# Pacing of the Pool engine's indirect row gathers and scatters with periodic filler memsets

A Trainium2 kernel in raw Bass, reviewed for correctness before it was run.

## The reference

~~~python
import numpy as np
import jax
import jax.numpy as jnp
def _softmax(x, axis=-1):
    return jax.nn.softmax(x, axis=axis)
def _gelu(x):
    return jax.nn.gelu(x, approximate=True)
def _silu(x):
    return jax.nn.silu(x)
def _sigmoid(x):
    return jax.nn.sigmoid(x)
def _layernorm(x, axis=-1, eps=1e-05):
    m = jnp.mean(x, axis=axis, keepdims=True)
    v = jnp.var(x, axis=axis, keepdims=True)
    return (x - m) / jnp.sqrt(v + eps)
def _scatter_add(tgt, idx, src, axis=0):
    return tgt.at[idx].add(src)
def _segment_sum(src, seg, n):
    return jax.ops.segment_sum(src, seg, n)
kernel_name = 'mk_macaron_d2_jaxref_r8_398cfe'
def setup_inputs(seed: int=0):
    np.random.seed(seed)
    _w = jnp.asarray
    def _L0_attn_setup():
        import jax, jax.numpy as jnp
        import numpy as np
        B, S, D = (4, 256, 128)
        def _wkv(k, v, time_decay, u):
            w = -jnp.exp(time_decay)
            b, s, d = k.shape
            aa = jnp.zeros((b, d), k.dtype)
            bb = jnp.zeros((b, d), k.dtype)
            pp = jnp.full((b, d), -1e+30, k.dtype)
            def step(carry, kv):
                aa, bb, pp = carry
                kk, vv = kv
                ww = u + kk
                p = jnp.maximum(pp, ww)
                e1 = jnp.exp(pp - p)
                e2 = jnp.exp(ww - p)
                out = (e1 * aa + e2 * vv) / (e1 * bb + e2)
                ww2 = w + pp
                p2 = jnp.maximum(ww2, kk)
                e1b = jnp.exp(ww2 - p2)
                e2b = jnp.exp(kk - p2)
                return ((e1b * aa + e2b * vv, e1b * bb + e2b, p2), out)
            _, outs = jax.lax.scan(step, (aa, bb, pp), (k.transpose(1, 0, 2), v.transpose(1, 0, 2)))
            return outs.transpose(1, 0, 2)
        key = jax.random.key(seed)
        ks = jax.random.split(key, 10)
        s = 0.02
        return {'x': jax.random.normal(ks[0], (B, S, D), jnp.float32), 'time_mix_k': jax.random.uniform(ks[1], (1, 1, D), jnp.float32), 'time_mix_v': jax.random.uniform(ks[2], (1, 1, D), jnp.float32), 'time_mix_r': jax.random.uniform(ks[3], (1, 1, D), jnp.float32), 'time_decay': jax.random.normal(ks[4], (D,), jnp.float32) * 0.1, 'time_first': jax.random.normal(ks[5], (D,), jnp.float32) * 0.1, 'Wk': jax.random.normal(ks[6], (D, D), jnp.float32) * s, 'Wv': jax.random.normal(ks[7], (D, D), jnp.float32) * s, 'Wr': jax.random.normal(ks[8], (D, D), jnp.float32) * s, 'Wo': jax.random.normal(ks[9], (D, D), jnp.float32) * s}
    _L0_attn_in = _L0_attn_setup()
    def _L0_ffn_setup():
        import jax, jax.numpy as jnp
        import numpy as np
        D, F, E, K = (128, 344, 8, 2)
        key = jax.random.key(seed)
        k0, k1, k2, k3, k4 = jax.random.split(key, 5)
        s = 0.02
        x = jax.random.normal(k0, (2, 64, D), jnp.float32)
        Ws = jax.random.normal(k1, (D, E), jnp.float32) * s
        bs = jnp.zeros((E,), jnp.float32)
        Wg = jax.random.normal(k2, (E, D, F), jnp.float32) * s
        Wu = jax.random.normal(k3, (E, D, F), jnp.float32) * s
        Wd = jax.random.normal(k4, (E, F, D), jnp.float32) * s
        return {'x': x, 'Ws': Ws, 'bs': bs, 'Wg': Wg, 'Wu': Wu, 'Wd': Wd}
    _L0_ffn_in = _L0_ffn_setup()
    def _L1_attn_setup():
        import jax, jax.numpy as jnp
        import numpy as np
        EMBED_DIM = 128
        NUM_HEADS = 16
        HEAD_DIM = EMBED_DIM // NUM_HEADS
        SCALING = HEAD_DIM ** (-0.5)
        EPS = 1e-05
        def _rope(seq_len):
            inv_freq = 1.0 / 10000.0 ** (jnp.arange(0, HEAD_DIM, 2, dtype=jnp.float32) / HEAD_DIM)
            freqs = jnp.arange(seq_len, dtype=jnp.float32)[:, None] * inv_freq[None, :]
            emb = jnp.concatenate([freqs, freqs], axis=-1)
            return (jnp.cos(emb), jnp.sin(emb))
        def _rotate(x, cos, sin):
            d = x.shape[-1]
            x1, x2 = (x[..., :d // 2], x[..., d // 2:])
            rotated = jnp.concatenate([-x2, x1], axis=-1)
            return x * cos + rotated * sin
        key = jax.random.key(seed)
        ks = jax.random.split(key, 6)
        B, S, D = (2, 256, EMBED_DIM)
        scale = D ** (-0.5)
        return {'x': jax.random.normal(ks[0], (B, S, D), jnp.float32), 'Wq': jax.random.normal(ks[1], (D, D), jnp.float32) * scale, 'Wk': jax.random.normal(ks[2], (D, D), jnp.float32) * scale, 'Wv': jax.random.normal(ks[3], (D, D), jnp.float32) * scale, 'Wg': jax.random.normal(ks[4], (D, D), jnp.float32) * scale, 'Wo': jax.random.normal(ks[5], (D, D), jnp.float32) * scale, 'gn_w': jnp.ones((D,), jnp.float32), 'gn_b': jnp.zeros((D,), jnp.float32)}
    _L1_attn_in = _L1_attn_setup()
    def _L1_ffn_setup():
        import jax, jax.numpy as jnp
        import numpy as np
        B, T, D, E, H, K = (2, 256, 128, 8, 512, 2)
        key = jax.random.key(seed)
        ks = jax.random.split(key, 8)
        s = 0.02
        return {'x': jax.random.normal(ks[0], (B, T, D), jnp.float32), 'rw1': jax.random.normal(ks[1], (D, D), jnp.float32) * s, 'rb1': jnp.zeros((D,), jnp.float32), 'rw2': jax.random.normal(ks[2], (D, E), jnp.float32) * s, 'rb2': jnp.zeros((E,), jnp.float32), 'we1': jax.random.normal(ks[3], (E, D, H), jnp.float32) * s, 'be1': jnp.zeros((E, H), jnp.float32), 'we2': jax.random.normal(ks[4], (E, H, D), jnp.float32) * s, 'be2': jnp.zeros((E, D), jnp.float32)}
    _L1_ffn_in = _L1_ffn_setup()
    _d = {'L0_attn_x': _L0_attn_in['x'], 'L0_attn_time_mix_k': _L0_attn_in['time_mix_k'], 'L0_attn_time_mix_v': _L0_attn_in['time_mix_v'], 'L0_attn_time_mix_r': _L0_attn_in['time_mix_r'], 'L0_attn_time_decay': _L0_attn_in['time_decay'], 'L0_attn_time_first': _L0_attn_in['time_first'], 'L0_attn_Wk': _L0_attn_in['Wk'], 'L0_attn_Wv': _L0_attn_in['Wv'], 'L0_attn_Wr': _L0_attn_in['Wr'], 'L0_attn_Wo': _L0_attn_in['Wo'], 'L0_ffn_Ws': _L0_ffn_in['Ws'], 'L0_ffn_bs': _L0_ffn_in['bs'], 'L0_ffn_Wg': _L0_ffn_in['Wg'], 'L0_ffn_Wu': _L0_ffn_in['Wu'], 'L0_ffn_Wd': _L0_ffn_in['Wd'], 'L1_attn_Wq': _L1_attn_in['Wq'], 'L1_attn_Wk': _L1_attn_in['Wk'], 'L1_attn_Wv': _L1_attn_in['Wv'], 'L1_attn_Wg': _L1_attn_in['Wg'], 'L1_attn_Wo': _L1_attn_in['Wo'], 'L1_attn_gn_w': _L1_attn_in['gn_w'], 'L1_attn_gn_b': _L1_attn_in['gn_b'], 'L1_ffn_rw1': _L1_ffn_in['rw1'], 'L1_ffn_rb1': _L1_ffn_in['rb1'], 'L1_ffn_rw2': _L1_ffn_in['rw2'], 'L1_ffn_rb2': _L1_ffn_in['rb2'], 'L1_ffn_we1': _L1_ffn_in['we1'], 'L1_ffn_be1': _L1_ffn_in['be1'], 'L1_ffn_we2': _L1_ffn_in['we2'], 'L1_ffn_be2': _L1_ffn_in['be2']}
    _x0 = _d['L0_attn_x']
    _d['L0_attn_x'] = jax.random.normal(jax.random.fold_in(jax.random.key(seed), 1), (2, 1024, 128), dtype=_x0.dtype)
    del _x0
    return _d
def reference(L0_attn_x, L0_attn_time_mix_k, L0_attn_time_mix_v, L0_attn_time_mix_r, L0_attn_time_decay, L0_attn_time_first, L0_attn_Wk, L0_attn_Wv, L0_attn_Wr, L0_attn_Wo, L0_ffn_Ws, L0_ffn_bs, L0_ffn_Wg, L0_ffn_Wu, L0_ffn_Wd, L1_attn_Wq, L1_attn_Wk, L1_attn_Wv, L1_attn_Wg, L1_attn_Wo, L1_attn_gn_w, L1_attn_gn_b, L1_ffn_rw1, L1_ffn_rb1, L1_ffn_rw2, L1_ffn_rb2, L1_ffn_we1, L1_ffn_be1, L1_ffn_we2, L1_ffn_be2):
    def _L0_attn_ref(x, time_mix_k, time_mix_v, time_mix_r, time_decay, time_first, Wk, Wv, Wr, Wo):
        import jax, jax.numpy as jnp
        import numpy as np
        B, S, D = (4, 256, 128)
        def _wkv(k, v, time_decay, u):
            w = -jnp.exp(time_decay)
            b, s, d = k.shape
            aa = jnp.zeros((b, d), k.dtype)
            bb = jnp.zeros((b, d), k.dtype)
            pp = jnp.full((b, d), -1e+30, k.dtype)
            def step(carry, kv):
                aa, bb, pp = carry
                kk, vv = kv
                ww = u + kk
                p = jnp.maximum(pp, ww)
                e1 = jnp.exp(pp - p)
                e2 = jnp.exp(ww - p)
                out = (e1 * aa + e2 * vv) / (e1 * bb + e2)
                ww2 = w + pp
                p2 = jnp.maximum(ww2, kk)
                e1b = jnp.exp(ww2 - p2)
                e2b = jnp.exp(kk - p2)
                return ((e1b * aa + e2b * vv, e1b * bb + e2b, p2), out)
            _, outs = jax.lax.scan(step, (aa, bb, pp), (k.transpose(1, 0, 2), v.transpose(1, 0, 2)))
            return outs.transpose(1, 0, 2)
        shifted = jnp.concatenate([jnp.zeros_like(x[:, :1, :]), x[:, :-1, :]], axis=1)
        xk = x * time_mix_k + shifted * (1.0 - time_mix_k)
        xv = x * time_mix_v + shifted * (1.0 - time_mix_v)
        xr = x * time_mix_r + shifted * (1.0 - time_mix_r)
        k = jnp.einsum('bsd,ed->bse', xk, Wk)
        v = jnp.einsum('bsd,ed->bse', xv, Wv)
        r = jax.nn.sigmoid(jnp.einsum('bsd,ed->bse', xr, Wr))
        wkv = _wkv(k, v, time_decay, time_first)
        out = jnp.einsum('bsd,ed->bse', r * wkv, Wo)
        return out
    def _L0_ffn_ref(x, Ws, bs, Wg, Wu, Wd):
        import jax, jax.numpy as jnp
        import numpy as np
        D, F, E, K = (128, 344, 8, 2)
        b, n, d = x.shape
        xt = x.reshape(-1, d)
        logits = xt @ Ws + bs
        topk_w, topk_idx = jax.lax.top_k(logits, K)
        topk_w = jax.nn.softmax(topk_w, axis=-1)
        combine = jnp.sum(jax.nn.one_hot(topk_idx, E, dtype=xt.dtype) * topk_w[..., None], axis=1)
        g = jnp.einsum('td,edf->tef', xt, Wg)
        u = jnp.einsum('td,edf->tef', xt, Wu)
        h = jax.nn.silu(g) * u
        y = jnp.einsum('tef,efd->ted', h, Wd)
        out = jnp.einsum('ted,te->td', y, combine)
        return out.reshape(b, n, d)
    def _L1_attn_ref(x, Wq, Wk, Wv, Wg, Wo, gn_w, gn_b):
        import jax, jax.numpy as jnp
        import numpy as np
        EMBED_DIM = 128
        NUM_HEADS = 16
        HEAD_DIM = EMBED_DIM // NUM_HEADS
        SCALING = HEAD_DIM ** (-0.5)
        EPS = 1e-05
        def _rope(seq_len):
            inv_freq = 1.0 / 10000.0 ** (jnp.arange(0, HEAD_DIM, 2, dtype=jnp.float32) / HEAD_DIM)
            freqs = jnp.arange(seq_len, dtype=jnp.float32)[:, None] * inv_freq[None, :]
            emb = jnp.concatenate([freqs, freqs], axis=-1)
            return (jnp.cos(emb), jnp.sin(emb))
        def _rotate(x, cos, sin):
            d = x.shape[-1]
            x1, x2 = (x[..., :d // 2], x[..., d // 2:])
            rotated = jnp.concatenate([-x2, x1], axis=-1)
            return x * cos + rotated * sin
        B, S, D = x.shape
        H, Dh = (NUM_HEADS, HEAD_DIM)
        def split_heads(t):
            return t.reshape(B, S, H, Dh).transpose(0, 2, 1, 3)
        q = split_heads(x @ Wq.T)
        k = split_heads(x @ Wk.T)
        v = split_heads(x @ Wv.T)
        cos, sin = _rope(S)
        q = _rotate(q, cos, sin)
        k = _rotate(k, cos, sin)
        retention = jnp.einsum('bhsd,bhtd->bhst', q, k) * SCALING
        gammas = 1.0 - 2.0 ** (-5.0 - jnp.arange(H, dtype=jnp.float32))
        diff = jnp.arange(S)[:, None] - jnp.arange(S)[None, :]
        causal = diff >= 0
        decay = jnp.where(causal, gammas[:, None, None] ** jnp.maximum(diff, 0).astype(jnp.float32), 0.0)
        retention = retention * decay[None]
        out = jnp.einsum('bhst,bhtd->bhsd', retention, v)
        out = out.transpose(0, 2, 1, 3).reshape(B * S, H, Dh)
        mean = out.mean(axis=-1, keepdims=True)
        var = out.var(axis=-1, keepdims=True)
        out = (out - mean) * jax.lax.rsqrt(var + EPS)
        out = out * gn_w.reshape(H, Dh) + gn_b.reshape(H, Dh)
        out = out.reshape(B, S, D)
        gate = jax.nn.silu(x @ Wg.T)
        return gate * out @ Wo.T
    def _L1_ffn_ref(x, rw1, rb1, rw2, rb2, we1, be1, we2, be2):
        import jax, jax.numpy as jnp
        import numpy as np
        B, T, D, E, H, K = (2, 256, 128, 8, 512, 2)
        b, t, d = x.shape
        xt = x.reshape(b * t, d)
        n = xt.shape[0]
        logits = jax.nn.silu(xt @ rw1 + rb1) @ rw2 + rb2
        _, idx = jax.lax.top_k(logits, K)
        mask = jnp.zeros((n, E), bool).at[jnp.arange(n)[:, None], idx].set(True)
        w = jax.nn.softmax(jnp.where(mask, logits, -jnp.inf), axis=1)
        h = jax.nn.silu(jnp.einsum('nd,edh->enh', xt, we1) + be1[:, None, :])
        eo = jnp.einsum('enh,ehd->end', h, we2) + be2[:, None, :]
        y = xt + jnp.einsum('ne,end->nd', w, eo)
        return y.reshape(b, t, d)
    x = L0_attn_x
    x = x + 0.5 * _L0_ffn_ref(_layernorm(x, axis=-1), L0_ffn_Ws, L0_ffn_bs, L0_ffn_Wg, L0_ffn_Wu, L0_ffn_Wd)
    x = x + _L0_attn_ref(_layernorm(x, axis=-1), L0_attn_time_mix_k, L0_attn_time_mix_v, L0_attn_time_mix_r, L0_attn_time_decay, L0_attn_time_first, L0_attn_Wk, L0_attn_Wv, L0_attn_Wr, L0_attn_Wo)
    x = x + 0.5 * _L0_ffn_ref(_layernorm(x, axis=-1), L0_ffn_Ws, L0_ffn_bs, L0_ffn_Wg, L0_ffn_Wu, L0_ffn_Wd)
    x = x + 0.5 * _L1_ffn_ref(_layernorm(x, axis=-1), L1_ffn_rw1, L1_ffn_rb1, L1_ffn_rw2, L1_ffn_rb2, L1_ffn_we1, L1_ffn_be1, L1_ffn_we2, L1_ffn_be2)
    x = x + _L1_attn_ref(_layernorm(x, axis=-1), L1_attn_Wq, L1_attn_Wk, L1_attn_Wv, L1_attn_Wg, L1_attn_Wo, L1_attn_gn_w, L1_attn_gn_b)
    x = x + 0.5 * _L1_ffn_ref(_layernorm(x, axis=-1), L1_ffn_rw1, L1_ffn_rb1, L1_ffn_rw2, L1_ffn_rb2, L1_ffn_we1, L1_ffn_be1, L1_ffn_we2, L1_ffn_be2)
    return x
_drawn_inputs = setup_inputs
def setup_inputs(seed=0):
    import zlib
    import numpy as np
    out = dict(_drawn_inputs(seed))
    spreads = {'L0_ffn_bs': (0.0, 0.8),
     'L1_attn_gn_w': (1.0, 0.2),
     'L1_attn_gn_b': (0.0, 0.589),
     'L1_ffn_rb1': (0.0, 2.0),
     'L1_ffn_rb2': (0.0, 0.8),
     'L1_ffn_be1': (0.0, 0.8),
     'L1_ffn_be2': (0.0, 0.398)}
    factors = {'L0_attn_time_mix_k': 8.0,
     'L0_attn_time_mix_v': 8.0,
     'L0_attn_time_mix_r': 8.0,
     'L0_attn_time_decay': 8.0,
     'L0_attn_time_first': 8.0,
     'L0_attn_Wk': 8.0,
     'L0_attn_Wv': 3.358,
     'L0_attn_Wr': 8.0,
     'L0_attn_Wo': 3.443,
     'L0_ffn_Ws': 8.0,
     'L0_ffn_Wg': 6.939,
     'L0_ffn_Wu': 6.83,
     'L0_ffn_Wd': 6.838,
     'L1_ffn_rw1': 8.0,
     'L1_ffn_rw2': 8.0,
     'L1_ffn_we1': 4.761}
    for name, (base, spread) in spreads.items():
        noise = np.random.default_rng([zlib.crc32(name.encode()), seed]).standard_normal(out[name].shape)
        drawn = base * np.exp(spread * noise) if base else spread * noise
        out[name] = jnp.asarray(drawn.astype(out[name].dtype))
    for name, factor in factors.items():
        out[name] = (out[name] * factor).astype(out[name].dtype)
    return out
~~~

## The kernel before

This version passed the check below.

Parts that the change does not touch are left out, as marked.

~~~python
from contextlib import ExitStack
import numpy as np
import concourse.bass as bass
from concourse import mybir
F32 = mybir.dt.float32
BF16 = mybir.dt.bfloat16
F16 = mybir.dt.float16
I32 = mybir.dt.int32
I16 = mybir.dt.int16
ALU = mybir.AluOpType
ACT = mybir.ActivationFunctionType
AX = mybir.AxisListType
P = 128
NB, S = 2, 1024
NT = S // P
HALF = 512
NH = S // HALF
HT = HALF // P
E, K = 8, 2
F0, F1 = 344, 512
CH = [-(-F0 // P), -(-F1 // P)]
WD = [2 * F0, F1]
UP = [F0 + CH[0] * P, F1]
WIDE = [WD[k] + CH[k] * P for k in range(2)]
KIND = {0: 0, 2: 0, 3: 1, 5: 1}
CALL = {0: 0, 2: 1, 3: 0, 5: 1}
SUB = {0: 0, 2: 1, 3: 2, 5: 3}
GRP = 4
TILES = K * S // P + E - 1
NG = -(-TILES // GRP)
NSB = GRP * NG
NPAIR = -(-TILES // 2)
GROUPS = [1, 1, 2] + [GRP] * ((TILES - 4) // GRP) + [(TILES - 4) % GRP] * ((TILES - 4) % GRP > 0)
GSTART = [sum(GROUPS[:g]) for g in range(len(GROUPS))]
NGR = len(GROUPS)
GROUP_OF = [g for g, n in enumerate(GROUPS) for _ in range(n)]
RING = 8
ROUND23 = 65536.0
WHOLE = float(1 << 23)
UP_TO_WHOLE = (P - 1) / (2 * P)
PASSES = [(0, 0), (0, 1), (2, 0), (2, 1), (3, 0), (3, 1), (5, 0), (5, 1)]
FIRST1 = PASSES.index((3, 0))
H, DH = 16, 8
NCH = S // P
EPS = 1e-5
RSQRT_MAGIC = float(0x5F3759DF)
BELOW = -3.0e38
MIX, DECAY, FIRST, RB1 = 0, 3, 4, 5
WS = 6
BS = WS + 2 * E
NCOL = BS + 2 * E
K_ID, K_BLOCK, K_GQ, K_GK = (P * i for i in range(4))
K_TIE = 4 * P
K_SEG = K_TIE + E * E
K_ONE = K_SEG + E * NT
K_J = K_ONE + E
K_QMASK = K_J + NSB
K_G128 = K_QMASK + 4
K_QUAD = K_G128 + 1
K_PART = K_QUAD + 4
NCONST = K_PART + 3
B_TRI, B_ONE, B_SEL = 0, P, 2 * P
NBC = B_SEL + E * P
M_MIX, M_O, M_QK, M_V, M_G, M_RO, M_R1 = 0, 3 * P, 4 * P, 8 * P, 9 * P, 10 * P, 11 * P
NSQ = 12 * P
NBIAS = F1 + P
T_OUT = 0
T_V = DH * (P + 1)
T_VAR = T_V + DH * P
T_BACK = T_VAR + (2 * NCH - 1) * H
T_ROPE = T_BACK + NCH * P
T_WIDE = T_ROPE + 2 * S
T_RAW = T_WIDE + 2 * S
NRET = T_RAW + 2 * NCH * DH
TURNS = {
    "pe":
        "b c b2 a b7 e b2 e a e a c3 e a d2 a c a c a2 c2 d c e c a2 d2 a e a2 c d a2 d a c a d a d a e a2 d a4 d a3 d2 "
        "c a2 d2 a e a2 d e a2 c d a c a d a c d e a5 d2 a3 d2 a2 e a d c d c a2 d e a4 d e c a2 d a3 d a d a b e b6 a "
        "b5 a2 d2 c a b3 a b a b d a e d a d a2 d a2 b a d a e b a b d a2 d a2 e d a b a d a b a2 d a2 d a d a2 d b4 a2 "
        "b d b4 d b2 e a e a3 e d a2 d a2 c e c5 d a c2 a c4 e c2 a2 d a d2 a c a c2 a d a c a2 e a c d e a d a c a d "
        "a2 d a d c a3 c d a2 d a2 d e a2 d a c2 a c2 a d c5 d a3 d a c a d c a2 d2 e a d e a2 e a d a3 d a e a d a2 d "
        "a2 d a2 d a e a2 d b d b2 a b2 a d b4 a b2 a d e a3 e b d2 a3 b a2 d a e a d a d a2 e a d e a2 d2 a3 e a2 d2 "
        "a3 d a d a2 d e a d2 a2 d2 a2 d2 e b a d2 a e a c a c2 d c2 b c2 d c2 a e a c d2 c a e d a d c a d a d a c b a "
        "d a d a d a e d2 a e a e d2 a d a d a d2 e b a3 d2 e a d a2 d a b4 d b4 d b2 e b2 d b2 a b2 e b4 a2 d b2 a b3 "
        "e b d b4 a d b4 a b4 d b d b a b6 d a d b a2 b3 d2 b a d a d b2 d b13 c10 b c2 b c4 e c4 e a e a c d c e c4 d "
        "a c2 a c5 d c a c4 d e c a c3 a c4 d2 a2 c4 d2 c a d e a d c a c a c2 d a e d a d a d c2 a c3 d c5 d c a d a d "
        "a c d2 e c a2 e2 a d2 e a d a2 d a d e d a d a d a e a d a2 d3 e a2 d a d2 e a d a d a d2 a2 d a e a d a d2 a "
        "d2 a d",
    "dve":
        "b a b d b4 e b8 d e c b5 g b2 c2 g c7 b c2 a c2 a3 c3 a c a c a3 c f a2 c a14 b2 a b3 a b2 a b3 a b5 a2 b a b5 "
        "a b2 a b2 a b2 a b2 a b a b a b a b3 a b5 a b3 a b a b4 a2 b4 c b3 c8 a c2 a c a c4 a2 b c4 a c2 a c2 a c3 a "
        "c3 a c a c a c a c3 a c4 a c4 a c a c4 a2 c3 a c4 a6 b2 a b3 a b a b2 a b4 a b2 f b a2 b3 a b a b a b2 a7 c b "
        "a b a2 c21 b c f b24 c b2 c b18 c b25 c b c b c8 b c5 b3 c2 b c3 b2 c45 b c8 b c2 b c3 b2 c b2 c b c b2 c b c5 "
        "b c3 b c",
    "act":
        "b d b3 e b f b2 a b d e d c a d e c d c2 e a c2 a d c f e d a f a e a d g a d2 a f d2 a f d h a d a2 e d a f a "
        "c g d f d2 a f e a c d2 a f d c e a2 f e c d a2 d3 f a c a f e a f d c d a e d f a g a d g e a d2 a f c d a d "
        "c b5 e b a f a d f c d a d b2 a f d2 e a2 d a f d a e d b d f b a3 d f a d e a d f d a f b a d b2 a b3 f2 d2 "
        "e2 a d a e d a d c2 f a e c3 b d2 c d a2 d f a c e f a c a d a c d e d2 f a2 d f c d e f a d a d a d a f a d a "
        "c3 d f c2 e c a d f a2 d f d a2 f d f e d2 e2 a3 d2 f a d e a d2 f a d a e a f b a b d2 f b2 a b4 a d2 f e a e "
        "d f a2 d a b d2 f e c a d a e d a f e d a f d2 a d a2 f d e d a d f a d f e a d a f d a d h f a d a h a d f d "
        "a d e d a d c f a c4 e f a d c2 a c d f a e d2 a2 f d a e d2 f a b d a b a d2 f a2 d f b a e a e f d2 h f a2 d "
        "e d f a2 e f d2 a d a d f a e d2 a b a b3 a f b2 d c b d2 a e f b2 a2 e d f a d2 a f d a d e a d f a2 d a f b2 "
        "d2 f a2 f a f b8 c6 d c2 d e2 d a2 e d2 a2 d f e a f d a d b d e a d a d f c2 d f a2 e d f d a3 d3 f a e a c2 "
        "f c d c3 a c2 d f d a3 f a f d2 e a2 d3 e2 a d e f a d a f d2 f a e a d f d a3 d2 e c f a2 d f d a e d a d a "
        "f2 a d a d2 f a d a d e a f d2 a e a d2 f a2 f a f a f",
    "pool":
        "b a h b c e a h d c13 e3 c2 e c3 e c3 e2 c e c e2 g a e3 d2 e a e2 a d e f e6 d8 f d2 f d2 f d f d f d2 f d f "
        "d2 f3 d f13 c11 e c e c4 e c4 e7 c3 e10 d4 e d e2 d5 f d4 f2 d f d2 f2 d f d2 f d f2 d f d c4 f c f c f c f4 c "
        "f5 c5 e c3 e c5 e2 c2 e11 d2 e d2 e4 d e3 d8 g d f d2 f d3 f d2 f d f6 d f13 c8 e c2 e c4 e c2 e c e2 c e c e3 "
        "c4 e10 d9 e d3 f e d2 e f d2 f2 d2 f d3 f2 d f d f15",
    "sp":
        "a2 c a b c3 b c6 b c2 a3 d a c a2 b6 a6 c2 b6 a4 b4 a2 b e b a3 d2 a b4 d e2 d e2",
}
def weave(turns, *programs):
    for turn in turns.split():
        for _ in range(int(turn[1:] or 1)):
            next(programs["abcdefghijkl".index(turn[0])], None)
    assert not any(next(program, True) is None for program in programs)
class Steps:
    def __init__(self, sem, names):
        self.sem, self.names = sem, list(names)
    def done(self, rnd, name):
        return rnd * len(self.names) + (self.names.index(name) + 1)
def heads(ap, *sizes):
    if len(sizes) == 2:
        return ap.rearrange("p (a b) -> p a b", a=sizes[0])
    return ap.rearrange("p (a b c) -> p a b c", a=sizes[0], b=sizes[1])
def build_block(nc, x_in, w0_in, w1_in, cols_in, sq_in, gn_in, const_in, bconst_in, bias_in, rope_in, decay_in, out):
    ctx = ExitStack()
    with ctx:
        def sb(name, shape, dt=F32):
            return ctx.enter_context(nc.sbuf_tensor(name, shape, dt))
        def sem(name):
            return ctx.enter_context(nc.semaphore(name))
        xn_dram = [[nc.dram_tensor(f"tokens_in{k}_{b}", [S, P], F32).ap() for b in range(NB)] for k in range(2)]
        ys_dram = [nc.dram_tensor(f"tokens_out{b}", [K * S + TILES * P, P], F32).ap() for b in range(NB)]
        x = sb("x", [P, NB * NT, P])
        w_all = [sb(f"w{k}", [P, E * WIDE[k]]) for k in range(2)]
        colv = sb("colv", [P, NCOL])
        sq = sb("sq", [P, NSQ])
        const = sb("const", [P, NCONST])
        bconst = sb("bconst", [P, NBC], BF16)
        btri = sb("btri", [P, P], BF16)
        bparts = sb("bparts", [P, P], BF16)
        bias_raw = sb("bias_raw", [P, P])
        bias_part = sb("bias_part", [P, P], BF16)
        less_last = sb("less_last", [P, P])
        ones = sb("ones", [P, NT])
        gn = sb("gn", [P, 2])
        scale = sb("scale", [P, 3])
        gam = sb("gam", [P, 4, H])
        gamma = sb("gamma", [P, 1])
        stripes = sb("stripes", [P, H + NCH])
        stats = sb("stats", [P, NB, NT, 6])
        mv = sb("mv", [P, NB, NT, 2])
        root = sb("root", [P, NB, 4, NT])
        xn = sb("xn", [P, NB, NT, P])
        xnT = sb("xnT", [P, NB, 1 + S])
        zT = sb("zT", [P, NB, S])
        lg = sb("lg", [P, NB, 2, NT * E])
        top = sb("top", [P, NB, 2, NT])
        is_top = sb("is_top", [P, NB, NT * E])
        so_far = sb("so_far", [P, NB, NT * E])
        pick = sb("pick", [P, NB, K, NT * E])
        sel = sb("sel", [P, NB, NT * E], BF16)
        carry = sb("carry", [P, NB, NT * E], BF16)
        gap = sb("gap", [P, NB, 2, NT])
        tiles = sb("tiles", [P, NB, 3, E])
        slot = sb("slot", [P, NB, NT * E])
        mine = sb("mine", [P, NB, K, NT * E])
        pos = sb("pos", [P, NB, K * NT])
        ended = sb("ended", [P, NB, NSB, E])
        owner = sb("owner", [P, NB, NSB])
        cw = sb("cw", [P, NB, K, NT])
        low_bits = sb("low_bits", [P, NB, K * NT], I16)
        high_bits = sb("high_bits", [P, NB, K * NT], I16)
        in_tile = sb("in_tile", [P, NB, NSB, K * NT], F16)
        row_of = sb("row_of", [P, NB, NSB], I32)
        idx_in = sb("idx_in", [P, NB, NSB], I32)
        idx_out = sb("idx_out", [P, NB, NSB], I32)
        iota = sb("iota", [P, P])
        token_id = sb("token_id", [P, K * NT])
        spare_row = sb("spare_row", [P, NSB])
        token_half = sb("token_half", [P, K * NT], F16)
        row_key = sb("row_key", [P, P, NT], I16)
        tile_key = sb("tile_key", [P, NSB, K * NT], I16)
        per_tile = sb("per_tile", [P, P], BF16)
        part_up = sb("part_up", [P, E], BF16)
        te = sb("te", [P, NB * NSB], I32)
        xs = sb("xs", [P, RING, P])
        w_up = sb("w_up", [P, 3, UP[0]])
        xT_kept = sb("xT_kept", [P, RING * P])
        gate = sb("gate", [P, 2, CH[0] * P])
        hT = sb("hT", [P, 2, CH[1] * P])
        own_row = hT[:, 0, 0:P + 1]
        ys = sb("ys", [P, RING, P])
        yg = sb("yg", [P, NB, K, NT, P])
        mixer = sb("mixer", [P, 3 * (1 + S) + 4 * S + S + 6 * P + 5])
        def carver(ap):
            cursor = [0]
            def carve(*shape):
                n = int(np.prod(shape))
                part = ap[:, cursor[0]:cursor[0] + n]
                cursor[0] += n
                assert cursor[0] <= ap.shape[1]
                return heads(part, *shape) if len(shape) > 1 else part
            return carve
        carve = carver(mixer[:, :])
        rw_pp, rw_aa, rw_bb = (carve(1 + S) for _ in range(3))
        rw_ex = carve(4, S)
        rw_t = carve(S)
        rw_w = carve(6, P)
        rw_v = carve(5)
        start = rw_ex.rearrange("p a b -> p (a b)")
        bconst_raw = start[:, 0:NBC]
        carve = carver(mixer[:, :])
        r_qk = carve(2, S)
        r_st = heads(r_qk[:, 0, 0:3 * P], 3, P)
        r_kv = carve(S)
        r_sq = r_og = r_kv
        r_S = carve(S)
        r_m = carve(2, S)
        r_gate, r_o = carve(S), carve(S)
        r_t = heads(r_o, 2, HALF)
        ret = w_all[0][:, 0:NRET]
        rope = heads(ret[:, T_ROPE:T_ROPE + 2 * S], 2, S)
        rope_wide = heads(ret[:, T_WIDE:T_WIDE + 2 * S], 2 * NCH, H, DH)
        rope_raw = heads(ret[:, T_RAW:T_RAW + 2 * NCH * DH], 2, NCH, DH)
        bank = [ctx.enter_context(nc.psum_tensor(f"bank{i}", [P, HALF], F32))[:, :] for i in range(4)]
        pair = [ctx.enter_context(nc.psum_tensor(f"pair{b}", [P, S], F32))[:, :] for b in range(NB)]
        bank += [pair[b][:, i * HALF:(i + 1) * HALF] for b in range(NB) for i in range(NH)]
        CB = [4, 6]
        xT, ybank = bank[2:4]
        ld_x0 = [sem(f"ld_x0_{i}") for i in range(NH)]
        ld_x1 = sem("ld_x1")
        ld_sel = sem("ld_sel")
        ld_const = sem("ld_const")
        ld_bconst = sem("ld_bconst")
        ld_bias = sem("ld_bias")
        ld_sq = sem("ld_sq")
        ld_ret = sem("ld_ret")
        ld_rope = sem("ld_rope")
        ld_w = [sem(f"ld_w{k}") for k in range(2)]
        ld_xs = [sem(f"ld_xs{i}") for i in range(RING)]
        st_out = sem("st_out")
        zero_kept = sem("zero_kept")
        st_xn = [sem(f"st_xn{b}") for b in range(NB)]
        ld_yg = [[sem(f"ld_yg{b}_{i}") for i in range(NT // 2)] for b in range(NB)]
        keys = Steps(sem("keys"), ["ones", "iota", "own", "row", "row1", "token", "spare", "spare1", "half"])
        key_rows = Steps(sem("key_rows"), ["tile", "row"])
        per_tile_made = sem("per_tile_made")
        mixed = sem("mixed")
        ones_made = sem("ones_made")
        st_ones = sem("st_ones")
        less_made = sem("less_made")
        ld_be1 = sem("ld_be1")
        FOLD_PE = Steps(sem("fold_pe"), [f"e{e}" for e in range(E)])
        FOLD_ACT = Steps(sem("fold_act"), [f"e{e}" for e in range(E)])
        NEWTON = [f"newton{i}{s}" for i in range(3) for s in "abc"]
        SETUP = Steps(sem("setup"), ["bconst", "btri", "sel", "p1", "r1", "b1", "p2", "r2", "m2", "b2", "p3", "m3", "b3"])
        NORM = [Steps(sem(f"norm{b}_dve"), ["st0"] + [s for t in range(1, NT) for s in (f"st{t}", f"ag{t - 1}")]
                      + [f"ag{NT - 1}", "eps", "guess"] + NEWTON + ["nmr"] + [f"xn{t}" for t in range(HT)])
                for b in range(NB)]
        NM_PE = [Steps(sem(f"norm{b}_pe"), [f"tr{i}" for i in range(NH)]) for b in range(NB)]
        NM_ACT = [Steps(sem(f"norm{b}_act"), [f"xn{t}" for t in range(HT, NT)] + [f"xnT{i}" for i in range(NH)])
                  for b in range(NB)]
        Z_PE = [Steps(sem(f"hidden{b}_pe"), ["z0", "z1"]) for b in range(NB)]
        Z_ACT = [Steps(sem(f"hidden{b}_act"), ["z0", "z1"]) for b in range(NB)]
        RT_PE = [Steps(sem(f"route{b}_pe"), ["logits", "count", "table"]) for b in range(NB)]
        RT_ACT = [Steps(sem(f"route{b}_act"), ["tanh"]) for b in range(NB)]
        RT_DVE = [Steps(sem(f"route{b}_dve"),
                        ["lg", "top0", "eq0", "nth0", "pick0", "rest", "top1", "eq1", "nth1", "pick1", "sel", "carry",
                         "gap", "tiles", "end", "start", "slot", "mine", "pos", "high", "tile_hot",
                         "low", "tile_id", "row_hot0", "row_hot1", "ended", "owner", "te", "row_of", "in", "unused",
                         "out", "w0", "w1"]) for b in range(NB)]
        RES = [Steps(sem(f"res{b}"), [f"res{i}" for i in range(NH)]) for b in range(NB)]
        ADD = [Steps(sem(f"add{b}"), ["a0"] + [s for t in range(1, NT) for s in (f"a{t}", f"b{t - 1}")]
                     + [f"b{NT - 1}"]) for b in range(NB)]
        xT_ready = sem("xT_ready")
        xT_copied = sem("xT_copied")
        w_copied = sem("w_copied")
        up_ready = sem("up_ready")
        gate_ready = sem("gate_ready")
        h_done = sem("h_done")
        down_done = sem("down_done")
        y_copied = sem("y_copied")
        st_ys = [sem(f"st_ys{i}") for i in range(RING // 2)]
        RW_SET = Steps(sem("rw_set"), [f"omm{i}" for i in range(3)] + ["neg", "pp0", "aa0", "bb0"])
        RW_W = Steps(sem("rw_w"), [f"w{i}" for i in range(6)])
        RW_EXP = Steps(sem("rw_exp"), ["exp"])
        RW_EXPS = [Steps(sem(f"rw_exps{b}"), ["exp_state", "exp_out"]) for b in range(NB)]
        RW_PE = [Steps(sem(f"rw_pe{b}"), ["k0", "k1", "v0", "v1", "r0", "r1"]) for b in range(NB)]
        RW_OUT = [Steps(sem(f"rw_out{b}"), [f"o{i}" for i in range(NH)]) for b in range(NB)]
        RW_ACT = [Steps(sem(f"rw_act{b}"), [f"th{i}" for i in range(NH)]) for b in range(NB)]
        RW_DVE = [Steps(sem(f"rw_dve{b}"), ["pp", "e1b", "e2b", "p", "e1", "e2", "bb", "kv", "aa", "d1", "n1", "n2", "den", "num"]
                       + [f"{s}{i}" for i in range(NH) for s in ("rec", "wkv", "rwkv")]) for b in range(NB)]
        RW_ADD = [Steps(sem(f"rw_add{b}"), [f"x{i}" for i in range(NH)]) for b in range(NB)]
        RE_PE = [Steps(sem(f"re_pe{b}"), [f"{n}{i}" for i in range(NH) for n in ("q", "qs", "k", "ks")] + ["g0", "g1"]
# ... lines 300 to 302 left out
        RE_ACT = [Steps(sem(f"re_act{b}"), ["gate0", "gate1"] + [f"{n}{i}" for i in range(NH) for n in ("o", "sq")])
                  for b in range(NB)]
        RE_DVE = [Steps(sem(f"re_dve{b}"), [f"{n}{i}" for i in range(NH) for n in ["t1q", "t2q", "q", "t1k", "t2k", "k"]]
# ... lines 306 to 308 left out
        RS_POOL = Steps(sem("rs_pool"), ["vzero", "var"])
        RS_COPY = Steps(sem("rs_copy"), ["wide", "neg", "diag", "v"])
        RS_PE = Steps(sem("rs_pe"), [f"rope{i}" for i in range(2 * NH)])
        RS_ACT = Steps(sem("rs_act"), [f"rope{i}" for i in range(2 * NH)])
        RS_DVE = Steps(sem("rs_dve"), ["half", "zero", "power", "base", "mine", "gamma", "row16", "row8"])
        RS_BACK = Steps(sem("rs_back"), ["neg", "own", "back"])
# ... lines 315 to 680 left out
        def _(act):
# ... lines 682 to 819 left out
                parts = [slice(i * HALF, (i + 1) * HALF) for i in range(NH)]
                for i in range(NH):
                    yield
                    if i == 0:
                        act.wait_ge(mixed, NB)
                        if b:
                            after(RE_PE[b - 1], 0, "x1")
                    after(RE_PE[b], 0, f"g{i}")
                    run(r_gate[:, parts[i]], bank[CB[b] + i][:], ACT.Silu, RE_ACT[b])
                for i in range(NH):
                    yield
                    after(RE_PE[b], 0, f"o{DH - 1}_{i}")
                    run(r_o[:, parts[i]], bank[CB[1 - b] + i][:], ACT.Copy, RE_ACT[b])
                    run(r_sq[:, parts[i]], bank[CB[1 - b] + i][:], ACT.Square, RE_ACT[b])
            def beside(b):
                yield from norm(0, b)
                yield from route(0, b)
                if b == 1:
                    yield from fold()
                yield from norm(1, b)
                yield from rwkv(b)
                for f in (2, 3):
                    yield from norm(f, b)
                    yield from route(f, b)
                if b == 0:
                    yield from rope_table()
                yield from norm(4, b)
                yield from retention(b)
                yield from norm(5, b)
                yield from route(5, b)
            act.wait_ge(ld_const, 16 * 2)
            nc.scalar.activation(rw_v[:, 3:4], colv[:, DECAY:DECAY + 1], ACT.Exp).then_inc(RW_EXP.sem, 1)
            weave(TURNS["act"], silus(), beside(0), beside(1), copies_w(), copies_x(), copies_y(), rwkv_weights(), retention_tables())
        @block.gpsimd
        def _(pool):
            nc.gpsimd.memset(xnT[:, :, 0:1], 0.0).then_inc(zero_kept, 1)
            nc.gpsimd.memset(ones[:, :], 1.0).then_inc(ones_made, 1)
            nc.gpsimd.memset(per_tile[:, :], 1.0 / P).then_inc(per_tile_made, 1)
            nc.gpsimd.memset(part_up[:, :], UP_TO_WHOLE).then_inc(per_tile_made, 1)
            def after(steps, rnd, name):
                pool.wait_ge(steps.sem, steps.done(rnd, name))
            def bias_setup():
                def step(ins):
                    ins.then_inc(SETUP.sem, 1)
                yield
                pool.wait_ge(ld_bconst, 16)
                step(nc.gpsimd.tensor_copy(bconst[:, 0:B_SEL], bconst_raw[:, 0:B_SEL]))
                after(SETUP, 0, "bconst")
                step(nc.gpsimd.tensor_tensor(btri[:], bconst[:, B_TRI:B_TRI + P], bconst[:, B_ONE:B_ONE + P], ALU.subtract))
                last = "btri"
                for i in range(3):
                    yield
                    if i == 0:
                        pool.wait_ge(ld_bias, 16)
                        pool.wait_ge(ld_sel, 16)
                        step(nc.gpsimd.tensor_copy(bconst[:, B_SEL:NBC], bconst_raw[:, B_SEL:NBC]))
                        pool.wait_ge(ld_const, 16 * 2)
                    after(SETUP, 0, "sel" if i == 0 else last)
                    step(nc.gpsimd.tensor_copy(bias_part[:], bias_raw[:]))
                    after(SETUP, 0, f"p{i + 1}")
                    if i < 2:
                        step(nc.gpsimd.tensor_tensor(bias_raw[:], bias_raw[:], bias_part[:], ALU.subtract))
                        after(SETUP, 0, f"r{i + 1}")
                    own = const[:, K_PART + i:K_PART + i + 1]
                    if i == 0:
                        step(nc.gpsimd.tensor_scalar(bparts[:], bias_part[:], own, None, ALU.mult))
                    else:
                        step(nc.gpsimd.tensor_scalar(bias_part[:], bias_part[:], own, None, ALU.mult))
                        after(SETUP, 0, f"m{i + 1}")
                        step(nc.gpsimd.tensor_tensor(bparts[:], bparts[:], bias_part[:], ALU.add))
                    last = f"b{i + 1}"
                after(SETUP, 0, last)
            def route_keys():
                yield
                pool.wait_ge(ld_const, 16 * 2)
                nc.gpsimd.tensor_copy(tile_key[:, :, :], const[:, K_J:K_J + NSB].unsqueeze(2).to_broadcast([P, NSB, K * NT]))\
                    .then_inc(key_rows.sem, 1)
                after(keys, 0, "iota")
                nc.gpsimd.tensor_copy(row_key[:, :, :], iota[:, :].unsqueeze(2).to_broadcast([P, P, NT])).then_inc(key_rows.sem, 1)
            def rwkv_setup():
                def step(ins):
                    ins.then_inc(RW_SET.sem, 1)
                yield
                pool.wait_ge(ld_const, 16 * 2)
                for j in range(3):
                    step(nc.gpsimd.tensor_scalar(rw_v[:, j:j + 1], colv[:, MIX + j:MIX + j + 1], -1.0, 1.0, ALU.mult, ALU.add))
                after(RW_EXP, 0, "exp")
                step(nc.gpsimd.tensor_scalar(rw_v[:, 4:5], rw_v[:, 3:4], -1.0, None, ALU.mult))
                for buf, value in ((rw_pp, -1e30), (rw_aa, 0.0), (rw_bb, 0.0)):
                    step(nc.gpsimd.memset(buf[:, 0:1], value))
                after(RW_SET, 0, "bb0")
            def retention_setup():
                def step(ins):
                    ins.then_inc(RS_POOL.sem, 1)
                g = nc.gpsimd
                same = const[:, K_BLOCK:K_BLOCK + P]
                own_head = heads(same, H, DH)[:, :, 0]
                yield
                pool.wait_ge(ld_rope, 16)
                step(g.memset(ret[:, T_VAR:T_VAR + (2 * NCH - 1) * H], 0.0))
                after(RS_POOL, 0, "vzero")
                at = T_VAR + (NCH - 1) * H
                step(g.tensor_scalar(ret[:, at:at + H], own_head, 1.0 / DH, None, ALU.mult))
            def tile_rows(table, b, j):
                return bass.IndirectOffsetOnAxis(table[:, b, j:j + 1], 0)
            def gather(f, b):
                p = PASSES.index((f, b))
                for j in range(TILES):
                    yield
                    if j == 0:
                        after(RT_DVE[b], SUB[f], "in")
                        pool.wait_ge(st_xn[b], 16 * NH * (SUB[f] + 1))
                        if KIND[f] == 1:
                            pool.wait_ge(st_ones, 16 * NB)
                    if p or j >= RING:
                        before = (p, j - RING) if j >= RING else (p - 1, max(i for i in range(TILES) if i % RING == j))
                        pool.wait_ge(xT_ready, before[0] * NGR + GROUP_OF[before[1]] + 1)
                    pool.indirect_dma_start(xs[:, j % RING, :], None, xn_dram[KIND[f]][b], tile_rows(idx_in, b, j))\
                        .then_inc(ld_xs[j % RING], 16)
            def scatter(f, b):
                p = PASSES.index((f, b))
                for j in range(TILES):
                    yield
                    if j == 0:
                        after(RT_DVE[b], SUB[f], "out")
                    pool.wait_ge(y_copied, p * NPAIR + j // 2 + 1)
                    pool.indirect_dma_start(ys_dram[b], tile_rows(idx_out, b, j), ys[:, j % RING, :], None)\
                        .then_inc(st_ys[j // 2 % (RING // 2)], 16)
            def rows_in(b):
                for f in KIND:
                    yield from gather(f, b)
            def rows_out(b):
                for f in KIND:
                    yield from scatter(f, b)
            weave(TURNS["pool"], bias_setup(), rwkv_setup(), rows_in(0), rows_in(1), rows_out(0), rows_out(1), retention_setup(), route_keys())
        @block.vector
        def _(dve):
            V = nc.vector
            def after(steps, rnd, name):
                dve.wait_ge(steps.sem, steps.done(rnd, name))
            def rsqrt_guess(steps, r, var, y, tag=""):
                after(steps, r, "eps" + tag)
                V.tensor_scalar(y.bitcast(I32), var.bitcast(I32), -0.5, RSQRT_MAGIC, ALU.mult, ALU.add).then_inc(steps.sem, 1)
            def newton(steps, r, var, y, t, tag=""):
                last = "guess"
                for i in range(3):
                    after(steps, r, last + tag)
                    V.scalar_tensor_tensor(t, y, -0.5, y, ALU.mult, ALU.mult).then_inc(steps.sem, 1)
                    after(steps, r, f"newton{i}a{tag}")
                    V.tensor_tensor(t, t, var, ALU.mult).then_inc(steps.sem, 1)
                    after(steps, r, f"newton{i}b{tag}")
                    V.scalar_tensor_tensor(y, t, 1.5, y, ALU.add, ALU.mult).then_inc(steps.sem, 1)
                    last = f"newton{i}c"
                after(steps, r, last + tag)
            def norm_stats(f, b, t):
                V.bn_stats(stats[:, b, t, :], x[:, b * NT + t, :]).then_inc(NORM[b].sem, 1)
                if t:
                    norm_mean(f, b, t - 1)
                if t == NT - 1:
                    norm_mean(f, b, t)
            def norm_mean(f, b, t):
                after(NORM[b], f, f"st{t}")
                V.bn_aggr(mv[:, b, t, :], stats[:, b, t, :]).then_inc(NORM[b].sem, 1)
            def norm_scaled(f, b):
                n = sum(g < f for g in KIND)
                var, y, t, shift = (root[:, b, a, :] for a in range(4))
                yield
                after(NORM[b], f, f"ag{NT - 1}")
                V.tensor_scalar(var, mv[:, b, :, 1], 1.0, EPS, ALU.mult, ALU.add).then_inc(NORM[b].sem, 1)
                rsqrt_guess(NORM[b], f, var, y)
                newton(NORM[b], f, var, y, t)
                V.scalar_tensor_tensor(shift, mv[:, b, :, 0], -1.0, y, ALU.mult, ALU.mult).then_inc(NORM[b].sem, 1)
                if f:
                    dve.wait_ge(st_xn[b], 16 * NH * n)
                    after(NM_PE[b], f - 1, f"tr{NH - 1}")
                for i in range(HT):
                    yield
                    V.tensor_scalar(xn[:, b, i, :], x[:, b * NT + i, :], mv[:, b, i, 0:1], y[:, i:i + 1],
                                    ALU.subtract, ALU.mult).then_inc(NORM[b].sem, 1)
            def route(f, b):
                k, v = KIND[f], SUB[f]
                R, own = RT_DVE[b], bank[CB[b]]
                def step(ins):
                    ins.then_inc(R.sem, 1)
                def each(ap):
                    return ap.unsqueeze(2).to_broadcast([P, NT, E])
                yield
                after(RT_PE[b], v, "logits")
                bias = colv[:, BS + k * E:BS + (k + 1) * E].unsqueeze(1).to_broadcast([P, NT, E])
                step(V.tensor_tensor(heads(lg[:, b, 0, :], NT, E), heads(own[:, 0:NT * E], NT, E), bias, ALU.add))
                last = "lg"
                for s in range(K):
                    yield
                    left = heads(lg[:, b, s, :], NT, E)
                    after(R, v, last)
                    step(V.tensor_reduce(top[:, b, s, :], left, AX.X, ALU.max))
                    after(R, v, f"top{s}")
                    step(V.tensor_tensor(heads(is_top[:, b, :], NT, E), left, each(top[:, b, s, :]), ALU.is_equal))
                    after(R, v, f"eq{s}")
                    step(V.tensor_tensor_scan(so_far[:, b, :], const[:, K_SEG:K_SEG + NT * E], is_top[:, b, :], 0.0, ALU.mult, ALU.add))
                    after(R, v, f"nth{s}")
                    step(V.scalar_tensor_tensor(pick[:, b, s, :], so_far[:, b, :], 1.0, is_top[:, b, :], ALU.is_equal, ALU.mult))
                    after(R, v, f"pick{s}")
                    if s == 0:
                        step(V.scalar_tensor_tensor(lg[:, b, 1, :], pick[:, b, 0, :], BELOW, lg[:, b, 0, :], ALU.mult, ALU.add))
                    last = "rest"
                yield
                step(V.tensor_tensor(by_tile(sel[:, b, :]), heads(pick[:, b, 0, :], NT, E), heads(pick[:, b, 1, :], NT, E), ALU.add))
                after(R, v, "sel")
                step(V.tensor_tensor_scan(carry[:, b, :], const[:, K_SEG:K_SEG + E * NT], sel[:, b, :], 0.0, ALU.mult, ALU.add))
                step(V.tensor_tensor(gap[:, b, 0, :], top[:, b, 0, :], top[:, b, 1, :], ALU.subtract))
                yield
                after(keys, 0, "half")
                after(RT_PE[b], v, "count")
                step(V.tensor_scalar(tiles[:, b, 0, :], own[:, 2 * NT * E:2 * NT * E + E], WHOLE, WHOLE, ALU.add, ALU.subtract))
                after(R, v, "tiles")
                step(V.tensor_tensor_scan(tiles[:, b, 1, :], const[:, K_ONE:K_ONE + E], tiles[:, b, 0, :], 0.0, ALU.mult, ALU.add))
                after(R, v, "end")
                step(V.scalar_tensor_tensor(tiles[:, b, 2, :], tiles[:, b, 1, :], ROUND23, tiles[:, b, 0, :], ALU.add, ALU.subtract))
                after(R, v, "start")
                step(V.scalar_tensor_tensor(heads(slot[:, b, :], NT, E), tiles[:, b, 2, :].unsqueeze(1).to_broadcast([P, NT, E]),
                                            float(P), heads(own[:, NT * E:2 * NT * E], NT, E), ALU.mult, ALU.add))
                after(R, v, "slot")
                step(V.tensor_tensor(mine[:, b, :, :], pick[:, b, :, :], slot[:, b, :].unsqueeze(1).to_broadcast([P, K, NT * E]), ALU.mult))
                after(R, v, "mine")
                step(V.tensor_reduce(pos[:, b, :], mine[:, b, :, :].rearrange("p s (t e) -> p (s t) e", e=E), AX.X, ALU.add))
                after(R, v, "pos")
                bits = heads(pos[:, b, :].bitcast(I16), K * NT, 2)[:, :, 0]
                step(V.tensor_scalar(high_bits[:, b, :], bits, 7, None, ALU.logical_shift_right))
                after(R, v, "high")
                after(key_rows, 0, "row")
                step(V.tensor_tensor(in_tile[:, b, :, :], tile_key[:, :, :],
# ... lines 1052 to 1361 left out
def constants():
# ... lines 1363 to 1372 left out
    const[:, K_SEG:K_SEG + E * NT] = np.tile(np.arange(NT) > 0, E)
# ... lines 1374 to 1399 left out
def kernel(**inputs):
    import concourse.bacc as bacc
    from concourse.bass_utils import run_bass_kernel_spmd
    a = {k: np.asarray(v) for k, v in inputs.items()}
    x = a["L0_attn_x"].reshape(NB * NT, P, P).transpose(1, 0, 2)
# ... lines 1405 to 1427 left out
    aps = [nc.dram_tensor(k, v.shape, mybir.dt.from_np(v.dtype), kind="ExternalInput").ap() for k, v in arrays.items()]
    out = nc.dram_tensor("out", (P, NB * NT, P), F32, kind="ExternalOutput").ap()
# ... lines 1430 to 1433 left out
~~~

## The change

The Pool queue issues 368 indirect DMAs, gathers into `xs` and scatters out of `ys`, often in close succession. The change spaces them out: a shared counter runs over both kinds, and before every `BURST`-th call the Pool engine clears a small scratch tensor, `rest`, which nothing else uses. The filler occupies Pool for a short time between pairs of transfers and leaves data, waits and semaphore counts as they were.

~~~diff
--- before.py
+++ after.py
@@ -1,5 +1,6 @@
 from contextlib import ExitStack
+import itertools
 import numpy as np
 import concourse.bass as bass
 from concourse import mybir
 F32 = mybir.dt.float32
@@ -34,8 +35,9 @@
 GSTART = [sum(GROUPS[:g]) for g in range(len(GROUPS))]
 NGR = len(GROUPS)
 GROUP_OF = [g for g, n in enumerate(GROUPS) for _ in range(n)]
 RING = 8
+BURST = 2
 ROUND23 = 65536.0
 WHOLE = float(1 << 23)
 UP_TO_WHOLE = (P - 1) / (2 * P)
 PASSES = [(0, 0), (0, 1), (2, 0), (2, 1), (3, 0), (3, 1), (5, 0), (5, 1)]
@@ -179,8 +181,9 @@
         row_of = sb("row_of", [P, NB, NSB], I32)
         idx_in = sb("idx_in", [P, NB, NSB], I32)
         idx_out = sb("idx_out", [P, NB, NSB], I32)
         iota = sb("iota", [P, P])
+        rest = sb("rest", [P, 256])
         token_id = sb("token_id", [P, K * NT])
         spare_row = sb("spare_row", [P, NSB])
         token_half = sb("token_half", [P, K * NT], F16)
         row_key = sb("row_key", [P, P, NT], I16)
@@ -921,8 +924,12 @@
                 at = T_VAR + (NCH - 1) * H
                 step(g.tensor_scalar(ret[:, at:at + H], own_head, 1.0 / DH, None, ALU.mult))
             def tile_rows(table, b, j):
                 return bass.IndirectOffsetOnAxis(table[:, b, j:j + 1], 0)
+            calls = itertools.count()
+            def rest_now():
+                if next(calls) % BURST == 0:
+                    nc.gpsimd.memset(rest[:, :], 0.0)
             def gather(f, b):
                 p = PASSES.index((f, b))
                 for j in range(TILES):
                     yield
@@ -933,8 +940,9 @@
                             pool.wait_ge(st_ones, 16 * NB)
                     if p or j >= RING:
                         before = (p, j - RING) if j >= RING else (p - 1, max(i for i in range(TILES) if i % RING == j))
                         pool.wait_ge(xT_ready, before[0] * NGR + GROUP_OF[before[1]] + 1)
+                    rest_now()
                     pool.indirect_dma_start(xs[:, j % RING, :], None, xn_dram[KIND[f]][b], tile_rows(idx_in, b, j))\
                         .then_inc(ld_xs[j % RING], 16)
             def scatter(f, b):
                 p = PASSES.index((f, b))
@@ -942,8 +950,9 @@
                     yield
                     if j == 0:
                         after(RT_DVE[b], SUB[f], "out")
                     pool.wait_ge(y_copied, p * NPAIR + j // 2 + 1)
+                    rest_now()
                     pool.indirect_dma_start(ys_dram[b], tile_rows(idx_out, b, j), ys[:, j % RING, :], None)\
                         .then_inc(st_ys[j // 2 % (RING // 2)], 16)
             def rows_in(b):
                 for f in KIND:
~~~

## The check

The check is the build for the chip, then a run in the instruction-level simulator with its race detector on. The run must end, and the outputs must be finite and agree with the reference within bounds. The ways it can end:

A. it passes
B. a data race: two accesses to the same memory (SBUF, PSUM or DRAM) that nothing orders, a PSUM bank conflict among them
C. a semaphore race: a wait that different increments can meet, or an increment or clear that is not ordered with a wait and can change what the wait sees
D. deadlock or hang: instructions wait on each other for ever, whether the build finds the cycle, the simulator stops, or the run times out
E. NaN or inf turns up in an output or on the way
F. wrong values: finite, but they differ from the reference by more than the check allows
G. a read of memory that was never written or still holds another tile's data, or an access out of bounds
H. the build refuses the kernel: no space, an operand or instruction that the hardware rules do not allow, or a check of the builder such as low-precision accumulation
I. the chip stops the program with an error

## The review, before the run

**Buffer `rest`, the only new memory.** It is `[P, 256]` F32. The sole writer is `nc.gpsimd.memset(rest[:, :], 0.0)`, and nothing reads it. There are 8 passes of `TILES` = 23 gathers and 23 scatters, so `rest_now()` is called 368 times and 184 memsets cover the same 1 KiB in each partition. None carries a `then_inc`, and no Pool wait names an earlier one.

**Are those writes ordered?** Take the first pass.
- `TURNS["pool"]` reaches `c13`, which runs gathers j = 0 to 12 of pass (0, 0).
- The guard `if p or j >= RING` is false for j = 0 to 7, so no `xT_ready` wait is issued there.
- The `RT_DVE` and `st_xn` waits occur only at j = 0, ahead of the first memset.
- The calls are numbered 0 to 7, so memsets fall at j = 0, 2, 4 and 6. Only two `indirect_dma_start` calls stand between each pair.

Four full overwrites of `rest` therefore sit in the Pool stream with program order alone between them. From j = 8 the wait on `xT_ready` follows from a gather's completion, not from a memset's.

**Does program order count?** The Trainium skill's "GPSIMD Engine Reference" says that completion gates what waits on the semaphore and does not hold back the next Pool instruction. On silicon each core writes its own 16 partitions and the value is always zero, so the data is harmless. A detector looks at accesses, not at whether anyone cares about the value.

The rest of this kernel respects same-engine hazards on Pool:
- `retention_setup` clears `T_VAR`, waits `after(RS_POOL, 0, "vzero")`, and only then overwrites a slice of it. That wait serves a Pool write after a Pool write and nothing else.
- `bias_setup` waits for `r2` before rewriting `bias_part` in place, which is a write after a read on Pool.

The new memsets break that discipline. The remaining doubt is whether the detector accepts write-after-write on one in-order engine. No visible line of the passing version shows such a pair left unordered outside PE.

**SBUF space.** Summing the visible `sb(...)` calls gives about 208,600 bytes per partition before the change and about 209,700 after. The limit is about 208 KiB, or about 212,800 bytes. Alignment padding over roughly 60 tensors should still leave a small margin. It looks safe but not roomy.

**Semaphores.** The memset increments nothing, so `ld_xs`, `st_ys`, `xT_ready` and `y_copied` keep their counts. Safe.

**Deadlock.** `rest_now()` adds no wait and no `yield`. The final assertion in `weave` and the turn counts are unaffected, and the memset sits after the existing waits. Safe.

**Ring reuse.** The waits on `xT_ready` for `xs` and `y_copied` for `ys` still precede their DMAs. A delayed gather only makes its consumer wait longer. Safe.

**Python scope.** `calls` and `rest_now` are defined in the Pool block before the generators run. `itertools` is imported at module level. `rest` is not rebound in the visible Pool code; the step named `"rest"` is only a string. Safe.

**Operand rules.** An F32 memset of 128 partitions by 256 elements in SBUF is legal on Pool, and no PSUM is touched. Safe.

**Numerics, NaN and uninitialised reads.** No value reaches an output from `rest`, and it is never read. Safe.

**Least trusted place:** the repeated memset of one `rest` buffer, first at gathers j = 0 and j = 2 of pass (0, 0), with no semaphore between them. A wait on the previous memset, or a fresh slice for each filler, would close it.

Chances: A 0.37, B 0.56, C 0.01, D 0.01, E 0.01, F 0.01, G 0.01, H 0.02, I 0.00

Forecast: B

## The result

The version failed with a data race.

~~~text
RaceCondition: Single-core race (core 0)
WRITE(rest) without proper synchronization with prior op WRITE(rest) which is Pool instruction #21, but this WRITE is only synchronized with Pool instructions through #20.
Prior Instruction I-12898 :  PL Memset wait:S[st_xn0]>=32 out=[dt.float32@rest_set:[[256, 128], [1, 256]]] mode=Const constant=0 
Current Instruction I-12905 :  PL Memset out=[dt.float32@rest_set:[[256, 128], [1, 256]]] mode=Const constant=0 
~~~

## The repair

A later version passed the same check. Against the failing version:

~~~diff
--- before.py
+++ after.py
@@ -240,18 +240,19 @@
         ld_sel = sem("ld_sel")
         ld_const = sem("ld_const")
         ld_bconst = sem("ld_bconst")
         ld_bias = sem("ld_bias")
         ld_sq = sem("ld_sq")
         ld_ret = sem("ld_ret")
         ld_rope = sem("ld_rope")
         ld_w = [sem(f"ld_w{k}") for k in range(2)]
         ld_xs = [sem(f"ld_xs{i}") for i in range(RING)]
+        rested = sem("rested")
         st_out = sem("st_out")
         zero_kept = sem("zero_kept")
         st_xn = [sem(f"st_xn{b}") for b in range(NB)]
         ld_yg = [[sem(f"ld_yg{b}_{i}") for i in range(NT // 2)] for b in range(NB)]
         keys = Steps(sem("keys"), ["ones", "iota", "own", "row", "row1", "token", "spare", "spare1", "half"])
         key_rows = Steps(sem("key_rows"), ["tile", "row"])
         per_tile_made = sem("per_tile_made")
         mixed = sem("mixed")
         ones_made = sem("ones_made")
@@ -921,20 +922,22 @@
                 pool.wait_ge(ld_rope, 16)
                 step(g.memset(ret[:, T_VAR:T_VAR + (2 * NCH - 1) * H], 0.0))
                 after(RS_POOL, 0, "vzero")
                 at = T_VAR + (NCH - 1) * H
                 step(g.tensor_scalar(ret[:, at:at + H], own_head, 1.0 / DH, None, ALU.mult))
             def tile_rows(table, b, j):
                 return bass.IndirectOffsetOnAxis(table[:, b, j:j + 1], 0)
             calls = itertools.count()
             def rest_now():
-                if next(calls) % BURST == 0:
-                    nc.gpsimd.memset(rest[:, :], 0.0)
+                n = next(calls)
+                if n % BURST == 0:
+                    nc.gpsimd.memset(rest[:, :], 0.0).then_inc(rested, 1)
+                    pool.wait_ge(rested, n // BURST + 1)
             def gather(f, b):
                 p = PASSES.index((f, b))
                 for j in range(TILES):
                     yield
                     if j == 0:
                         after(RT_DVE[b], SUB[f], "in")
                         pool.wait_ge(st_xn[b], 16 * NH * (SUB[f] + 1))
                         if KIND[f] == 1:
                             pool.wait_ge(st_ones, 16 * NB)
~~~

## Which parts matter

Each of these was run through the same check:

- only the part of the repair at lines 249 to 249 (from `st_out = sem("st_out")`) of the failing version: failed with a data race, as before

## Why

The fault is the bare filler in `rest_now()`. `nc.gpsimd.memset(rest[:, :], 0.0)` writes the whole of `rest` every time it runs, increments no semaphore, and no wait names it. The first two such memsets are two writes to the same bytes with only their place in the Pool stream to order them.

The trips can be counted from `TURNS["pool"]`, which begins `b a h b c e a h d c13`. The single `c` brings `rows_in(0)` to its first `yield`, and `c13` then runs the bodies of gathers j = 0 to 12 of pass (0, 0). The counter gives them calls 0 to 12. With `BURST = 2` the memset is emitted at j = 0, 2, 4 and so on.

The message fits the first of these. Its prior instruction carries `wait:S[st_xn0]>=32`. In `gather` that wait is `16 * NH * (SUB[f] + 1)`, which is 16 · 2 · 1 = 32 for f = 0, and it is issued only at j = 0. So Pool instruction #21 is the memset of j = 0 in pass (0, 0).

The next write of `rest` in Pool order is the memset of j = 2. For j below 8 in the first pass, `if p or j >= RING` is false, so no wait stands between them. The message prints the later memset with no wait, which agrees, although it does not number the trip. The Pool engine was known to be in step with its own instructions "through #20". No wait observed afterwards covers #21, so the second write is reported.

The two indirect DMAs between the memsets give no order either. Their increments go to `ld_xs` and report the transfers, not the memset.

The repair gives the memset a completion increment, `.then_inc(rested, 1)`, and follows it with `pool.wait_ge(rested, n // BURST + 1)`. On call n (even) the memset is number n/2 counted from 0, so after it the semaphore stands at n/2 + 1, exactly the value awaited. Over 8 · 23 · 2 = 368 calls there are 184 memsets, and the last wait, at n = 366, asks for 184. Only this one place increments `rested`, and Pool never has two of these memsets outstanding, so the wait has one meaning.

This orders the writes in fact and does not merely quiet the check: the next memset cannot be issued until the previous one has completed. It also makes the DMAs that follow wait for the filler to finish.

`rested = sem("rested")` only allocates the semaphore. The run with that line alone failed with a data race as before, so the increment and the wait carry the cure. `n = next(calls)` keeps the count for the wait value and orders nothing by itself.

Not settled by the runs: whether placing the wait just before the next memset would also pass (not run), and whether the increment without the wait would still fail (not run; nothing would then observe it). What the fillers do to speed is not shown.

## On a chip

Probably no harm to data: every one of these writes stores 0.0, nothing reads `rest`, and the Trainium skill's "GPSIMD Engine Reference" has each core write only its own 16 partitions of every instruction. For this pair the objection is the checker's alone. This rests on that page and the code; no hardware run is shown.

## The review in hindsight

The forecast and the cause were right. The deciding step was counting the calls through `c13`, noting that `if p or j >= RING` issues no wait for j = 0 to 7, and concluding that the overwrites have "program order alone between them". The comparison with `after(RS_POOL, 0, "vzero")`, a wait that serves only a Pool write after a Pool write, supplied evidence from the kernel itself that such pairs need a semaphore. The pair it named, j = 0 and j = 2, starts with the very memset that the message identifies by its wait on `st_xn0`.

One real flaw lies in the suggested cures. "A wait on the previous memset" is what the repair does, but "a fresh slice for each filler" does not fit if each slice keeps the filler's present size. The review itself counted 184 memsets of 1 KiB per partition and about 209,700 of about 212,800 bytes used, so 184 separate slices of that size have no room.

## What to carry to other kernels

When an instruction is added only for its timing, treat its output as a real buffer. If it runs more than once on the same bytes on Pool, this check wants each write ordered after the one before, as here by a completion increment and a wait, even though the engine is the same and even when nothing reads the data. Check that the wait value equals the count of increments on every call, and look for waits on the same engine elsewhere in the kernel as a sign that program order alone is not accepted.
